# A change to a kernel

A Trainium2 kernel in raw Bass. Each change is traced through the code before it is run; then its result is given, and at the end why.

## The inputs

From the reference program:

~~~python
kernel_name = 'mk_conv_preact_d2_conv_nchw32_r2_8fecf5'
~~~

The reference program's inputs, by name, type and shape:

~~~text
x: float32 [8, 32, 192, 192]
L0_conv_w_off: float32 [64, 32, 3, 3]
L0_conv_b_off: float32 [64]
L0_conv_w_dcn: float32 [32, 32, 3, 3]
L0_conv_b_dcn: float32 [32]
L1_conv_w1: float32 [32, 64]
L1_conv_b1: float32 [64]
L1_conv_w2: float32 [64, 288]
L1_conv_b2: float32 [288]
~~~

## The kernel

This version passes the check below.

~~~python
from contextlib import ExitStack
import numpy as np
import concourse.bass as bass
from concourse import mybir
F32 = mybir.dt.float32
BF16 = mybir.dt.bfloat16
U16 = mybir.dt.uint16
ALU = mybir.AluOpType
ACT = mybir.ActivationFunctionType
AX = mybir.AxisListType
P = 128
C = 32
G = P // C
B, H, W = 8, 192, 192
HW = H * W
WP = W + 2
NB = 4
CHUNKS = H // (G * NB)
HALF = NB // 2
N = NB * W
NH = HALF * W
BLOCKS = H // G
HID = 64
EPS = 1e-5
CNT = HW // G
STILES = 8
SBLOCKS = BLOCKS // STILES
SW = SBLOCKS * W
XS, SS, CS = 3, 3, 4
ABOVE, MID, BELOW = 0, 1, 2
BANK = 512
K_AVG, K_EYE, K_CEN = slice(0, P), slice(P, P + C), slice(P + C, P + C + 6)
M_REL, M_SQ, M_LOC, V_SQ, V_LOC, DEV, DEV_SQ, V_ALL, V_EPS, D_STD = (
    slice(i, i + 1) for i in range(10))
C_XM, C_XV, C_OB, C_DB, C_YM, C_YV, C_HID, C_TAP, C_WB = 0, 1, 2, 4, 5, 6, 7, 8, 14
BANDS = [(g, o) for o in range(2) for g in range(G) if 0 <= g - o <= 2]
LOADED = 16 * (1 + 5 * len(BANDS) + 3 * G + 1)
X_STEPS, Y_STEPS = 9, 14
LERPS = 6
PADDED = 4
def x_dmas(j):
    return 3 + (j in (0, CHUNKS - 1))
def s_dmas(j):
    return 4 + (j % SS == SS - 1 and j != CHUNKS - 1) + (j % SS == 0 and j != 0)
def ring_total(b, j, slots, dmas):
    mine = range(j % slots, CHUNKS, slots)
    return b * (16 * sum(dmas(i) for i in mine)) + 16 * sum(dmas(i) for i in mine if i <= j)
def ring_before(b, j, slots, dmas):
    return ring_total(b, j, slots, dmas) - 16 * dmas(j)
def wait(eng, sem, value):
    if not isinstance(value, int) or value > 0:
        eng.wait_ge(sem, value)
def pads_set(b, j):
    return PADDED * b + (min(j, 2) + 1 if j < CHUNKS - 1 else PADDED)
def small_base(b):
    if isinstance(b, int):
        if b == 0:
            return 3
        if b == B:
            return 7 + 9 * (B - 2) + 6
    return (b - 1) * 9 + 7
def block_kernel(nc, x, w_off, b_off, w_dcn, b_dcn, w1, b1, w2, b2, consts, out):
    with ExitStack() as ctx:
        def sb(name, shape, dt=F32):
            return ctx.enter_context(nc.sbuf_tensor(name, shape, dt))
        def sem(name):
            return ctx.enter_context(nc.semaphore(name))
        xv = [sb(f"xv{s}", [P, 3, NB, WP]) for s in range(XS)]
        nb = [sb(f"nb{s}", [P, 3, NB, W]) for s in range(2)]
        du = [sb(f"du{s}", [P, NB, W]) for s in range(2)]
        dv = [sb(f"dv{s}", [P, NB, W]) for s in range(2)]
        mu = [sb(f"mu{s}", [P, NB, W], BF16) for s in range(2)]
        mv = [sb(f"mv{s}", [P, NB, W], BF16) for s in range(2)]
        sc = [sb(f"sc{s}", [P, NB, WP]) for s in range(2)]
        sa = sb("sa", [P, SS * NB, WP])
        sw = sb("sw", [P, SS * NB, WP])
        yc = [sb(f"yc{s}", [P, NB, W]) for s in range(CS)]
        ya = sb("ya", [P, BLOCKS, WP])
        yb = sb("yb", [P, BLOCKS, WP])
        ot = [sb(f"ot{s}", [P, NB, W]) for s in range(2)]
        st = [sb(f"st{s}", [P, SW]) for s in range(2)]
        junk = sb("junk", [P, N], BF16)
        wo = sb("wo", [P, 2, 3, 2 * C])
        wos = sb("wos", [P, 2, 3, 2 * C])
        wd = sb("wd", [P, 3, 2 * C])
        wds = sb("wds", [P, 3, 2 * C])
        wy = sb("wy", [P, 3, 2 * C])
        w1r = sb("w1r", [P, HID])
        w2r = sb("w2r", [HID, 6, P])
        b2r = sb("b2r", [P, 6])
        b1c = sb("b1c", [HID, 1])
        bo = sb("bo", [P, 2])
        bd = sb("bd", [P, 1])
        kc = sb("kc", [P, P + C + 6])
        zero = sb("zero", [P, 2 * WP])
        xs1 = sb("xs1", [P, STILES])
        xs2 = sb("xs2", [P, STILES])
        ys1 = sb("ys1", [P, 2 * CHUNKS])
        ys2 = sb("ys2", [P, CHUNKS])
        xn = sb("xn", [P, 16])
        yn = sb("yn", [P, 16])
        half = sb("half", [P, 1])
        npiv = sb("npiv", [P, 1])
        mx = sb("mx", [P, 1])
        vx = sb("vx", [P, 1])
        rx = sb("rx", [P, 1])
        nmx = sb("nmx", [P, 1])
        mxs = sb("mxs", [P, 1])
        mxp = sb("mxp", [P, 1])
        nmy = sb("nmy", [P, 1])
        my = sb("my", [P, 1])
        vy = sb("vy", [P, 1])
        ry = sb("ry", [P, 1])
        my_neg = sb("my_neg", [P, 1])
        pooled = sb("pooled", [P, 1])
        hid = sb("hid", [HID, 1])
        tapr = sb("tapr", [P, 6])
        tap = sb("tap", [P, 6])
        ob = sb("ob", [P, 2])
        db = sb("db", [P, 1])
        wb = sb("wb", [P, 1])
        z = ctx.enter_context(nc.psum_tensor("z", [P, 2, 2, BANK], F32))
        dc = ctx.enter_context(nc.psum_tensor("dc", [P, 2, BANK], F32))
        dw = ctx.enter_context(nc.psum_tensor("dw", [P, BANK], F32))
        sm = ctx.enter_context(nc.psum_tensor("sm", [P, BANK], F32))
        loaded = sem("loaded")
        cleared = sem("cleared")
        x_in = [sem(f"x_in{s}") for s in range(XS)]
        st_in = [sem(f"st_in{s}") for s in range(2)]
        y_in = [sem(f"y_in{s}") for s in range(CS)]
        s_sh = [sem(f"s_sh{s}") for s in range(SS)]
        y_sh = [sem(f"y_sh{s}") for s in range(CS)]
        o_out = [sem(f"o_out{s}") for s in range(2)]
        piv = sem("piv")
        centred = sem("centred")
        bo_half = sem("bo_half")
        st_used = sem("st_used")
        x_row = sem("x_row")
        y_row = sem("y_row")
        pads = sem("pads")
        off_mm = sem("off_mm")
        z_read = sem("z_read")
        mirror = sem("mirror")
        sided = sem("sided")
        prepped = sem("prepped")
        lerp = sem("lerp")
        x_free = sem("x_free")
        sampled = sem("sampled")
        dcn_mm = sem("dcn_mm")
        y_done = sem("y_done")
        y_sq = sem("y_sq")
        dw_mm = sem("dw_mm")
        o_done = sem("o_done")
        small = sem("small")
        small_rd = sem("small_rd")
        x_tot = sem("x_tot")
        y_tot = sem("y_tot")
        x_step = sem("x_step")
        y_step = sem("y_step")
        wo_ok = sem("wo_ok")
        wd_ok = sem("wd_ok")
        wy_ok = sem("wy_ok")
        mxs_ok = sem("mxs_ok")
        mxp_ok = sem("mxp_ok")
        nmy_ok = sem("nmy_ok")
        passed = sem("passed")
        block = ctx.enter_context(nc.Block())
        lines = x.rearrange("b h c w -> b (h c) w")
        lines_out = out.rearrange("b h c w -> b (h c) w")
        def blocks_of(t, b, first, count):
            return t[b, first:first + P * count, :].rearrange("(k p) w -> p k w", p=P)
        def wait_apart(eng, sem, value):
            if not isinstance(value, int):
                eng.wait_ge(sem, value)
                eng.sem_inc(passed, 1)
            elif value > 0:
                eng.wait_ge(sem, value)
        def cid(b, j):
            return b * CHUNKS + j
        def all_steps(eng, step):
            def image(b, last, own, nxt, prev, prev2):
                for j in range(last):
                    step(b, j, own, nxt, prev, prev2)
            image(0, CHUNKS, True, True, False, False)
            image(1, CHUNKS, True, True, True, False)
            with eng.Fori(2, B - 1) as b:
                image(b, CHUNKS, True, True, True, True)
            image(B - 1, CHUNKS, True, False, True, True)
            image(B, CHUNKS, False, False, True, True)
            image(B + 1, 2, False, False, False, True)
        def dw_at(b, j, prev, prev2):
            if j >= 2:
                return (b - 1, j - 2) if prev else None
            return (b - 2, CHUNKS - 2 + j) if prev2 else None
        def dcn_at(b, j, own, prev):
            if j >= 2:
                return [(b, j - 2)] if own else []
            if j == 0 and prev:
                return [(b - 1, CHUNKS - 2), (b - 1, CHUNKS - 1)]
            return []
        def y_at(b, j, own, prev):
            if j >= 3:
                return [(b, j - 3)] if own else []
            if j == 0 and prev:
                return [(b - 1, CHUNKS - 3)]
            if j == 1 and prev:
                return [(b - 1, CHUNKS - 2), (b - 1, CHUNKS - 1)]
            return []
        @block.sync
        def _(sp):
            def x_load(b, j):
                s, k = j % XS, j * NB
                n = cid(b, j)
                wait_apart(sp, x_free, n - XS + 1)
                pj = j - XS
                pb = b if pj >= 0 else b - 1
                if not (isinstance(pb, int) and pb < 0):
                    wait_apart(sp, y_in[pj % CS], ring_total(pb, pj % CHUNKS, CS, lambda i: 1))
                v, done = xv[s], x_in[s]
                for view in range(3):
                    line, k0, k1 = P * k + C * (view - 1), 0, NB
                    if j == 0 and view == ABOVE:
                        sp.dma_start(v[C:P, view, 0, 1:W + 1], lines[b, 0:P - C, :]).then_inc(done, 16)
                        k0 = 1
                    if j == CHUNKS - 1 and view == BELOW:
                        sp.dma_start(v[0:P - C, view, NB - 1, 1:W + 1], lines[b, H * C - P + C:H * C, :])\
                            .then_inc(done, 16)
                        k1 = NB - 1
                    sp.dma_start(v[:, view, k0:k1, 1:W + 1],
                                 blocks_of(lines, b, line + P * k0, k1 - k0)).then_inc(done, 16)
            def st_load(b, i):
                wait_apart(sp, st_used, b * STILES + i - 1)
                sp.dma_start(st[i % 2][:].rearrange("p (k w) -> p k w", w=W),
                             blocks_of(lines, b, P * SBLOCKS * i, SBLOCKS)).then_inc(st_in[i % 2], 16)
            def residual(b, j):
                s = j % CS
                n = cid(b, j)
                wait_apart(sp, x_in[j % XS], ring_total(b, j, XS, x_dmas))
                wait_apart(sp, y_sh[s], ring_before(b, j, CS, lambda i: 4))
                wait_apart(sp, y_sq, n - CS + 1)
                sp.dma_start(yc[s][:], xv[j % XS][:, MID, :, 1:W + 1]).then_inc(y_in[s], 16)
            def s_shift(b, j):
                n, s, k = cid(b, j), j % SS, (j % SS) * NB
                q, done = sc[j % 2], s_sh[j % SS]
                wait_apart(sp, sampled, n + 1)
                wait_apart(sp, dcn_mm, 2 * (n - 1))
                sp.dma_start(sa[C:P, k:k + NB, :], q[0:P - C, :, :]).then_inc(done, 16)
                sp.dma_start(sw[0:P - C, k:k + NB, :], q[C:P, :, :]).then_inc(done, 16)
                top, bottom = slice(0, C), slice(P - C, P)
                if s == SS - 1:
                    sp.dma_start(sa[top, k + 1:k + NB, :], q[bottom, 0:NB - 1, :]).then_inc(done, 16)
                    if j != CHUNKS - 1:
                        sp.dma_start(sa[top, 0:1, :], q[bottom, NB - 1:NB, :]).then_inc(done, 16)
                else:
                    sp.dma_start(sa[top, k + 1:k + NB + 1, :], q[bottom, :, :]).then_inc(done, 16)
                if s == 0:
                    sp.dma_start(sw[bottom, 0:NB - 1, :], q[top, 1:NB, :]).then_inc(done, 16)
                    if j != 0:
                        sp.dma_start(sw[bottom, SS * NB - 1:SS * NB, :], q[top, 0:1, :]).then_inc(done, 16)
                else:
                    sp.dma_start(sw[bottom, k - 1:k + NB - 1, :], q[top, :, :]).then_inc(done, 16)
            def y_shift(b, j):
                n, k, q, done = cid(b, j), j * NB, yc[j % CS], y_sh[j % CS]
                wait_apart(sp, y_done, 2 * (n + 1))
                nxt = j + 2 if j < CHUNKS - 1 else j + 1
                wait_apart(sp, dw_mm, 2 * (cid(b - 1, nxt)))
                sp.dma_start(ya[C:P, k:k + NB, 1:W + 1], q[0:P - C]).then_inc(done, 16)
                sp.dma_start(yb[0:P - C, k:k + NB, 1:W + 1], q[C:P]).then_inc(done, 16)
                top, bottom = slice(0, C), slice(P - C, P)
                m = NB - (j == CHUNKS - 1)
                sp.dma_start(ya[top, k + 1:k + 1 + m, 1:W + 1], q[bottom, 0:m]).then_inc(done, 16)
                m = int(j == 0)
                sp.dma_start(yb[bottom, k + m - 1:k + NB - 1, 1:W + 1], q[top, m:NB]).then_inc(done, 16)
            def store(b, j):
                n, s = cid(b, j), j % 2
                wait_apart(sp, o_done, 2 * (n + 1))
                sp.dma_start(blocks_of(lines_out, b, P * NB * j, NB), ot[s][:]).then_inc(o_out[s], 16)
            sp.dma_start(kc[:], consts).then_inc(loaded, 16)
            for i in range(2):
                st_load(0, i)
            sp.wait_ge(cleared, 4)
            for g, o in BANDS:
                c, m, t = slice(C * g, C * g + C), slice(C * o, C * o + C), slice(3 * o, 3 * o + 3)
                for i in range(2):
                    sp.dma_start(wo[c, i, :, m], w_off[g - o, i]).then_inc(loaded, 16)
                sp.dma_start(wd[c, :, m], w_dcn[g - o]).then_inc(loaded, 16)
                sp.dma_start(w2r[:, t, c], w2[g - o]).then_inc(loaded, 16)
                sp.dma_start(b2r[c, t], b2[g - o]).then_inc(loaded, 16)
            for g in range(G):
                c = slice(C * g, C * g + C)
                sp.dma_start(bo[c, :], b_off).then_inc(loaded, 16)
                sp.dma_start(bd[c, :], b_dcn).then_inc(loaded, 16)
                sp.dma_start(w1r[c, :], w1).then_inc(loaded, 16)
            sp.dma_start(b1c[:], b1).then_inc(loaded, 16)
            x_load(0, 0)
            for i in range(2, STILES):
                st_load(0, i)
            def step(b, j, own, nxt, prev, prev2):
                if own and j < CHUNKS - 1:
                    x_load(b, j + 1)
                if nxt and j == CHUNKS - 1:
                    x_load(b + 1, 0)
                if nxt and j < STILES:
                    st_load(b + 1, j)
                if own:
                    residual(b, j)
                before = dw_at(b, j - 1, prev, prev2) if j else (
                    (b - 2, CHUNKS - 3) if prev2 else None)
                if before:
                    store(*before)
                if j:
                    if own:
                        s_shift(b, j - 1)
                elif prev:
                    s_shift(b - 1, CHUNKS - 1)
                for y in y_at(b, j, own, prev):
                    y_shift(*y)
            all_steps(sp, step)
            store(B - 1, CHUNKS - 1)
            for s in range(2):
                sp.wait_ge(o_out[s], 16 * B * CHUNKS // 2)
        @block.tensor
        def _(pe):
            halves = (slice(0, 2 * C), slice(2 * C, P))
            def conv(acc, weights, above, below):
                for kx in range(3):
                    for m, view in zip(halves, (above, below)):
                        last = nc.tensor.matmul(acc[m, :], weights[:, kx, :], view[:, :, kx:kx + W],
                                                start=kx == 0, stop=kx == 2)
                return last
            def offsets(b, j, i):
                n, s = cid(b, j), j % XS
                if i == 0:
                    pe.wait_ge(x_in[s], ring_total(b, j, XS, x_dmas))
                    pe.wait_ge(pads, pads_set(b, j))
                    if j == 0:
                        pe.wait_ge(wo_ok, b + 1)
                wait(pe, z_read, 2 * (n - 1) + i + 1)
                for h in range(2):
                    k = slice(HALF * h, HALF * h + HALF)
                    last = conv(z[:, i, h, 0:NH], wos[:, i], xv[s][:, ABOVE, k, :], xv[s][:, BELOW, k, :])
                last.then_inc(off_mm, 1)
            def deform(b, j, h):
                n, k = cid(b, j), (j % SS) * NB + HALF * h
                if h == 0:
                    if j == 0:
                        pe.wait_ge(wd_ok, b + 1)
                    for i in (j - 1, j, j + 1):
                        if 0 <= i < CHUNKS:
                            pe.wait_ge(s_sh[i % SS], ring_total(b, i, SS, s_dmas))
                    pe.wait_ge(sampled, cid(b, min(j + 1, CHUNKS - 1)) + 1)
                wait(pe, y_done, 2 * (n - 1) + h + 1)
                conv(dc[:, h, 0:NH], wds, sa[:, k:k + HALF, :], sw[:, k:k + HALF, :]).then_inc(dcn_mm, 1)
            def depthwise(b, j, h):
                n, k = cid(b, j), j * NB + HALF * h
                if h == 0 and j == 0:
                    pe.wait_ge(wy_ok, b + 1)
                    for i in range(CHUNKS - CS, CHUNKS):
                        pe.wait_ge(y_sh[i % CS], ring_total(b, i, CS, lambda i: 4))
                wait(pe, o_done, 2 * n + h)
                conv(dw[:, 0:NH], wy, ya[:, k:k + HALF, :], yb[:, k:k + HALF, :]).then_inc(dw_mm, 1)
            def average(col, src, count):
                wait(pe, small_rd, count)
                nc.tensor.matmul(sm[:, col:col + 1], kc[:, K_AVG], src, start=True, stop=True)\
                    .then_inc(small, 1)
            def biases(cols, sets, mean, count):
                wait(pe, small_rd, count)
                for col, weights in zip(cols, sets):
                    for kx in range(3):
                        for m in halves:
                            last = nc.tensor.matmul(sm[m, col:col + 1], weights[:, kx, :], mean,
                                                    start=kx == 0, stop=kx == 2)
                last.then_inc(small, 1)
            pe.wait_ge(loaded, LOADED)
            def x_norm_mm(b, i, base):
                pe.wait_ge(x_step, X_STEPS * b + (1, 7)[i])
                average((C_XM, C_XV)[i], (xn[:, M_LOC], xn[:, V_ALL])[i], base + i)
            x_norm_mm(0, 0, 0)
            x_norm_mm(0, 1, 0)
            pe.wait_ge(wo_ok, 1)
            biases((C_OB, C_OB + 1), (wos[:, 0], wos[:, 1]), nmx[:], 2)
            def step(b, j, own, nxt, prev, prev2):
                base = small_base(b)
                k = 4 if prev else 0
                dwc, dcs = dw_at(b, j, prev, prev2), dcn_at(b, j, own, prev)
                if own:
                    offsets(b, j, 0)
                if j == 1 and prev:
                    pe.wait_ge(y_tot, b)
                    average(C_YM, yn[:, M_LOC], base)
                if j == 10 and nxt:
                    x_norm_mm(b + 1, 0, base + k + (2 if prev else 1))
                if own:
                    offsets(b, j, 1)
                if j == 1 and prev:
                    pe.wait_ge(y_step, Y_STEPS * (b - 1) + 7)
                    average(C_YV, yn[:, V_ALL], base + 1)
                if j == 10 and nxt:
                    x_norm_mm(b + 1, 1, base + k + (2 if prev else 1))
                if j == 2 and prev:
                    pe.wait_ge(wy_ok, b)
                    biases((C_WB,), (wy,), my_neg[:], base + 4 + (1 if own else 0))
                for h in range(2):
                    if dwc:
                        depthwise(*dwc, h)
                    if j == 1 and prev and h == 0:
                        pe.wait_ge(y_step, Y_STEPS * (b - 1) + 11)
                        wait(pe, small_rd, base + 2)
                        nc.tensor.matmul(sm[0:HID, C_HID:C_HID + 1], w1r[:], pooled[:],
                                         start=True, stop=True).then_inc(small, 1)
                    for d in dcs[:1]:
                        deform(*d, h)
                for d in dcs[1:]:
                    for h in range(2):
                        deform(*d, h)
                if j == 1 and prev:
                    pe.wait_ge(small_rd, base + 3)
                    for t in range(6):
                        last = nc.tensor.matmul(sm[:, C_TAP + t:C_TAP + t + 1], w2r[:, t, :], hid[:],
                                                start=True, stop=True)
                    last.then_inc(small, 1)
                if j == 1 and own:
                    pe.wait_ge(wd_ok, b + 1)
                    biases((C_DB,), (wds,), nmx[:], base + k)
                if j == CHUNKS - 1 and nxt:
                    pe.wait_ge(wo_ok, b + 2)
                    biases((C_OB, C_OB + 1), (wos[:, 0], wos[:, 1]), nmx[:],
                           base + k + (4 if prev else 3))
            all_steps(pe, step)
        @block.scalar
        def _(act):
            def offsets(b, j, i):
                n, s = cid(b, j), j % 2
                d, m = ((du, mu), (dv, mv))[i]
                act.wait_ge(off_mm, 2 * n + i + 1)
                wait(act, sampled, n - 1)
                nc.scalar.activation(d[s][:].rearrange("p (h k) w -> p h (k w)", h=2),
                                     z[:, i, :, 0:NH], ACT.Tanh, bias=ob[:, i:i + 1], scale=0.5)\
                    .then_inc(z_read, 1)
                act.wait_ge(z_read, 2 * n + i + 1)
                nc.scalar.activation(m[s][:], d[s][:], ACT.Relu, scale=-1.0).then_inc(prepped, 1)
                nc.scalar.activation(d[s][:], d[s][:], ACT.Abs, scale=0.5).then_inc(prepped, 1)
            def sides(b, j):
                n, s, v = cid(b, j), j % 2, xv[j % XS]
                act.wait_ge(x_in[j % XS], ring_total(b, j, XS, x_dmas))
                act.wait_ge(pads, pads_set(b, j))
                wait(act, sampled, n - 1)
                nc.scalar.activation(nb[s][:, :, :, 1:W], v[:, :, :, 1:W], ACT.Copy)
                nc.scalar.activation(nb[s][:, :, :, 0:1], v[:, :, :, 2:3], ACT.Copy).then_inc(sided, 1)
            def mirror_row(b, j):
                s, v = j % 2, xv[j % XS]
                q, k, to, of = ((slice(0, C), 0, ABOVE, BELOW) if j == 0 else
                                (slice(P - C, P), NB - 1, BELOW, ABOVE))
                act.wait_ge(sided, cid(b, j) + 1)
                nc.scalar.activation(v[q, to, k, 1:W + 1], v[q, of, k, 1:W + 1], ACT.Copy)
                nc.scalar.activation(nb[s][q, to, k, :], nb[s][q, of, k, :], ACT.Copy).then_inc(mirror, 1)
            def finish(b, j, h):
                n, s = cid(b, j), j % 2
                act.wait_ge(dw_mm, 2 * n + h + 1)
                if h == 0:
                    pj = j - 2
                    pb = b if pj >= 0 else b - 1
                    if not (isinstance(pb, int) and pb < 0):
                        act.wait_ge(o_out[s], ring_total(pb, pj % CHUNKS, 2, lambda i: 1))
                nc.scalar.activation(ot[s][:, HALF * h:HALF * h + HALF, :].rearrange("p k w -> p (k w)"),
                                     dw[:, 0:NH], ACT.Identity, bias=wb[:]).then_inc(o_done, 1)
            def x_sums(b, i):
                s = i % 2
                act.wait_ge(st_in[s], b * (16 * STILES // 2) + 16 * (i // 2 + 1))
                if i == 0:
                    act.wait_ge(piv, b + 1)
                nc.scalar.activation(st[s][:], st[s][:], ACT.Identity, bias=npiv[:],
                                     accum_out=xs1[:, i:i + 1]).then_inc(centred, 1)
                act.wait_ge(centred, b * STILES + i + 1)
                nc.scalar.activation(st[s][:], st[s][:], ACT.Square,
                                     accum_out=xs2[:, i:i + 1]).then_inc(st_used, 1)
            def y_square(b, j):
                n, s = cid(b, j), j % CS
                act.wait_ge(y_done, 2 * (n + 1))
                if j == 0:
                    act.wait_ge(x_step, X_STEPS * (b + 1))
                    if not (isinstance(b, int) and b == 0):
                        act.wait_ge(y_step, Y_STEPS * (b - 1) + 1)
                    nc.scalar.activation(nmy[:], nmx[:], ACT.Copy).then_inc(nmy_ok, 1)
                    act.wait_ge(nmy_ok, b + 1)
                wait(act, y_sq, n)
                nc.scalar.activation(junk[:], yc[s][:].rearrange("p k w -> p (k w)"), ACT.Square,
                                     bias=nmy[:], accum_out=ys2[:, j:j + 1]).then_inc(y_sq, 1)
            def totals(first, second, to_first, to_second, signal):
                nc.scalar.activation(first, first, ACT.Identity, scale=1.0 / CNT, accum_out=to_first)
                nc.scalar.activation(second, second, ACT.Identity, scale=1.0 / CNT,
                                     accum_out=to_second).then_inc(signal, 1)
            def x_totals(b):
                act.wait_ge(st_used, (b + 1) * STILES)
                totals(xs1[:], xs2[:], xn[:, M_REL], xn[:, V_SQ], x_tot)
            def y_totals(b):
                act.wait_ge(y_sq, (b + 1) * CHUNKS)
                totals(ys1[:], ys2[:], yn[:, M_LOC], yn[:, V_SQ], y_tot)
            def read(dst, src, count, func=ACT.Identity, **kw):
                act.wait_ge(small, count)
                nc.scalar.activation(dst, src, func, **kw).then_inc(small_rd, 1)
            def x_norm_read(i, count):
                read((mx, vx)[i][:], sm[:, (C_XM, C_XV)[i]:(C_XM, C_XV)[i] + 1], count)
            def off_bias(count):
                act.wait_ge(small, count)
                nc.scalar.activation(ob[:, 0:1], sm[:, C_OB:C_OB + 1], ACT.Identity, bias=bo[:, 0:1], scale=0.5)
                nc.scalar.activation(ob[:, 1:2], sm[:, C_OB + 1:C_OB + 2], ACT.Identity, bias=bo[:, 1:2],
                                     scale=0.5).then_inc(small_rd, 1)
                act.wait_ge(small_rd, count)
            act.wait_ge(loaded, LOADED)
            nc.scalar.activation(bo[:], bo[:], ACT.Copy, scale=0.5).then_inc(bo_half, 1)
            act.wait_ge(bo_half, 1)
            for i in range(STILES):
                x_sums(0, i)
            x_totals(0)
            x_norm_read(0, 1)
            x_norm_read(1, 2)
            off_bias(3)
            sides(0, 0)
            def step(b, j, own, nxt, prev, prev2):
                base = small_base(b)
                k = 4 if prev else 0
                dwc = dw_at(b, j, prev, prev2)
                if j == 1 and prev:
                    for y in y_at(b, j, own, prev):
                        y_square(*y)
                    y_totals(b - 1)
                    read(my[:], sm[:, C_YM:C_YM + 1], base + 1)
                if nxt and 0 < j <= STILES:
                    x_sums(b + 1, j - 1)
                    if j == STILES:
                        x_totals(b + 1)
                if j != 1:
                    for y in y_at(b, j, own, prev):
                        y_square(*y)
                if own:
                    offsets(b, j, 0)
                if j == 10 and nxt:
                    x_norm_read(0, base + k + (3 if prev else 2))
                if own:
                    offsets(b, j, 1)
                    if j in (0, CHUNKS - 1):
                        mirror_row(b, j)
                if j == 1 and prev:
                    read(vy[:], sm[:, C_YV:C_YV + 1], base + 2)
                if j == 10 and nxt:
                    x_norm_read(1, base + k + (4 if prev else 3))
                if j == 2 and prev:
                    read(wb[:], sm[:, C_WB:C_WB + 1], base + 5 + (1 if own else 0), bias=my[:])
                    act.wait_ge(small_rd, base + 5 + (1 if own else 0))
                if dwc:
                    finish(*dwc, 0)
                if j == 1 and prev:
                    read(hid[:], sm[0:HID, C_HID:C_HID + 1], base + 3, ACT.Relu, bias=b1c[:])
                if own and j < CHUNKS - 1:
                    sides(b, j + 1)
                elif nxt:
                    sides(b + 1, 0)
                if dwc:
                    finish(*dwc, 1)
                if j == 1 and prev:
                    read(tapr[:], sm[:, C_TAP:C_TAP + 6], base + 4)
                if j == 1 and own:
                    read(db[:], sm[:, C_DB:C_DB + 1], base + k + 1, bias=bd[:])
                if j == CHUNKS - 1 and nxt:
                    off_bias(base + k + (5 if prev else 4))
            all_steps(act, step)
        @block.vector
        def _(dve):
            def evacuate(b, j, h):
                n, s = cid(b, j), j % CS
                dve.wait_ge(dcn_mm, 2 * n + h + 1)
                if h == 0:
                    dve.wait_ge(y_in[s], ring_total(b, j, CS, lambda i: 1))
                    if j == 0:
                        dve.wait_ge(small_rd, small_base(b) + (1 if isinstance(b, int) and b == 0 else 5))
                        if not (isinstance(b, int) and b == 0):
                            dve.wait_ge(y_tot, b)
                y = yc[s][:, HALF * h:HALF * h + HALF, :].rearrange("p k w -> p (k w)")
                nc.vector.scalar_tensor_tensor(out=y, in0=dc[:, h, 0:NH], scalar=db[:], in1=y,
                                               op0=ALU.add, op1=ALU.add,
                                               accum_out=ys1[:, 2 * j + h:2 * j + h + 1])\
                    .then_inc(y_done, 1)
            def sample(b, j):
                n, s, v = cid(b, j), j % 2, xv[j % XS]
                at = n * LERPS
                q = nb[s]
                dve.wait_ge(sided, n + 1)
                wait_apart(dve, prepped, 4 * n + 1)
                if j in (0, CHUNKS - 1):
                    wait_apart(dve, mirror, 2 * b + 1 + (j > 0))
                m3 = mu[s][:].bitcast(U16).unsqueeze(1).to_broadcast([P, 3, NB, W])
                nc.vector.copy_predicated(q[:, :, :, 1:W - 1], m3[:, :, :, 1:W - 1],
                                          v[:, :, :, 3:W + 1]).then_inc(lerp, 1)
                m1 = mv[s][:].bitcast(U16)
                dve.wait_ge(lerp, at + 1)
                wait_apart(dve, prepped, 4 * n + 3)
                nc.vector.copy_predicated(v[:, ABOVE, :, 1:W + 1], m1, v[:, BELOW, :, 1:W + 1])
                nc.vector.copy_predicated(q[:, ABOVE], m1, q[:, BELOW]).then_inc(lerp, 1)
                pair = v[:, 0:2, :, 1:W + 1]
                u2 = du[s][:].unsqueeze(1).to_broadcast([P, 2, NB, W])
                dve.wait_ge(lerp, at + 2)
                nc.vector.tensor_tensor(q[:, 0:2], q[:, 0:2], pair, ALU.subtract).then_inc(lerp, 1)
                dve.wait_ge(lerp, at + 3)
                dve.wait_ge(prepped, 4 * n + 2)
                nc.vector.tensor_tensor(q[:, 0:2], q[:, 0:2], u2, ALU.mult).then_inc(lerp, 1)
                dve.wait_ge(lerp, at + 4)
                nc.vector.tensor_tensor(q[:, 0:2], q[:, 0:2], pair, ALU.add).then_inc(x_free, 1)
                dve.wait_ge(x_free, n + 1)
                nc.vector.tensor_tensor(q[:, 0], q[:, 0], q[:, 1], ALU.subtract).then_inc(lerp, 1)
                dve.wait_ge(lerp, at + 5)
                dve.wait_ge(prepped, 4 * n + 4)
                nc.vector.tensor_tensor(q[:, 0], q[:, 0], dv[s][:], ALU.mult).then_inc(lerp, 1)
                if j == 0:
                    nc.vector.tensor_copy(mxs[:], mx[:]).then_inc(mxs_ok, 1)
                    dve.wait_ge(mxs_ok, b + 1)
                pj = j - 2
                pb = b if pj >= 0 else b - 1
                if not (isinstance(pb, int) and pb < 0):
                    dve.wait_ge(s_sh[pj % CHUNKS % SS], ring_total(pb, pj % CHUNKS, SS, s_dmas))
                nc.vector.tensor_scalar(sc[s][:, :, 0:WP:WP - 1], zero[:, 0:2 * NB].rearrange(
                    "p (k e) -> p k e", e=2), mxs[:], None, ALU.add)
                if j == 0:
                    wait(dve, dcn_mm, 2 * (n - 2))
                    nc.vector.tensor_scalar(sa[0:C, 0, :], zero[0:C, 0:WP], mxs[0:C], None, ALU.add)
                if j == CHUNKS - 1:
                    dve.wait_ge(dcn_mm, 2 * (n - 2))
                    nc.vector.tensor_scalar(sw[P - C:P, SS * NB - 1, :], zero[P - C:P, 0:WP],
                                            mxs[P - C:P], None, ALU.add)
                dve.wait_ge(lerp, at + 6)
                nc.vector.tensor_tensor(sc[s][:, :, 1:W + 1], q[:, 0], q[:, 1], ALU.add)\
                    .then_inc(sampled, 1)
            dve.wait_ge(cleared, 6)
            def step(b, j, own, nxt, prev, prev2):
                if own:
                    sample(b, j)
                for d in dcn_at(b, j, own, prev):
                    for h in range(2):
                        evacuate(*d, h)
            all_steps(dve, step)
        @block.gpsimd
        def _(pool):
            ts, tt = nc.gpsimd.tensor_scalar, nc.gpsimd.tensor_tensor
            def pivot(b):
                wait_apart(pool, st_in[0], b * (16 * STILES // 2) + 16)
                ts(npiv[:], st[0][:, 0:1], -1.0, None, ALU.mult).then_inc(piv, 1)
            def x_norm(b, base):
                at = b * X_STEPS
                wait_apart(pool, x_tot, b + 1)
                tt(xn[:, M_LOC], xn[:, M_REL], npiv[:], ALU.subtract).then_inc(x_step, 1)
                tt(xn[:, M_SQ], xn[:, M_REL], xn[:, M_REL], ALU.mult).then_inc(x_step, 1)
                wait_apart(pool, x_step, at + 2)
                tt(xn[:, V_LOC], xn[:, V_SQ], xn[:, M_SQ], ALU.subtract).then_inc(x_step, 1)
                wait_apart(pool, small_rd, base + 1)
                ts(nmx[:], mx[:], -1.0, None, ALU.mult).then_inc(x_step, 1)
                wait_apart(pool, x_step, at + 4)
                tt(xn[:, DEV], xn[:, M_LOC], nmx[:], ALU.add).then_inc(x_step, 1)
                wait_apart(pool, x_step, at + 5)
                tt(xn[:, DEV_SQ], xn[:, DEV], xn[:, DEV], ALU.mult).then_inc(x_step, 1)
                wait_apart(pool, x_step, at + 6)
                tt(xn[:, V_ALL], xn[:, DEV_SQ], xn[:, V_LOC], ALU.add).then_inc(x_step, 1)
                wait_apart(pool, small_rd, base + 2)
                ts(xn[:, V_EPS], vx[:], EPS, None, ALU.add).then_inc(x_step, 1)
                wait_apart(pool, x_step, at + 8)
                tt(rx[:], xn[:, V_EPS], half[:], ALU.pow).then_inc(x_step, 1)
                wait_apart(pool, x_step, at + 9)
            def offset_weights(b):
                wait_apart(pool, off_mm, 2 * cid(b, 0))
                ts(wos[:], wo[:], rx[:], None, ALU.mult).then_inc(wo_ok, 1)
            def deform_weights(b):
                wait_apart(pool, dcn_mm, 2 * cid(b, 0))
                ts(wds[:], wd[:], rx[:], None, ALU.mult).then_inc(wd_ok, 1)
            def set_pads(b, j):
                n, v = cid(b, j), xv[j % XS]
                wait_apart(pool, off_mm, 2 * (n - XS + 1))
                if j == 0:
                    nc.gpsimd.tensor_copy(mxp[:], mx[:]).then_inc(mxp_ok, 1)
                    wait_apart(pool, mxp_ok, b + 1)
                if j in (0, CHUNKS - 1):
                    wait_apart(pool, x_free, n - XS + 1)
                    q, view, k = (slice(0, C), ABOVE, 0) if j == 0 else (slice(P - C, P), BELOW, NB - 1)
                    ts(v[q, view, k, 1:W + 1], zero[q, 0:W], mxp[q], None, ALU.add).then_inc(x_row, 1)
                    wait_apart(pool, x_row, 2 * b + (1 if j == 0 else 2))
                if j == CHUNKS - 1:
                    pool.sem_inc(pads, 1)
                    return
                for view in (ABOVE, BELOW):
                    last = ts(v[:, view, :, 0:WP:WP - 1],
                              zero[:, 0:2 * NB].rearrange("p (k e) -> p k e", e=2), mxp[:], None, ALU.add)
                last.then_inc(pads, 1)
            def y_norm(b, base):
                at = b * Y_STEPS
                wait_apart(pool, y_tot, b + 1)
                tt(yn[:, M_REL], yn[:, M_LOC], nmy[:], ALU.add).then_inc(y_step, 1)
                wait_apart(pool, y_step, at + 1)
                tt(yn[:, M_SQ], yn[:, M_REL], yn[:, M_REL], ALU.mult).then_inc(y_step, 1)
                wait_apart(pool, y_step, at + 2)
                tt(yn[:, V_LOC], yn[:, V_SQ], yn[:, M_SQ], ALU.subtract).then_inc(y_step, 1)
                wait_apart(pool, small_rd, base + 1)
                ts(my_neg[:], my[:], -1.0, None, ALU.mult).then_inc(y_step, 1)
                wait_apart(pool, y_step, at + 4)
                tt(yn[:, DEV], yn[:, M_LOC], my_neg[:], ALU.add).then_inc(y_step, 1)
                wait_apart(pool, y_step, at + 5)
                tt(yn[:, DEV_SQ], yn[:, DEV], yn[:, DEV], ALU.mult).then_inc(y_step, 1)
                wait_apart(pool, y_step, at + 6)
                tt(yn[:, V_ALL], yn[:, DEV_SQ], yn[:, V_LOC], ALU.add).then_inc(y_step, 1)
                wait_apart(pool, small_rd, base + 2)
                ts(yn[:, V_EPS], vy[:], EPS, None, ALU.add).then_inc(y_step, 1)
                wait_apart(pool, y_step, at + 8)
                tt(ry[:], yn[:, V_EPS], half[:], ALU.pow).then_inc(y_step, 1)
                wait_apart(pool, y_step, at + 9)
                tt(yn[:, D_STD], yn[:, DEV], ry[:], ALU.mult).then_inc(y_step, 1)
                wait_apart(pool, y_step, at + 10)
                ts(pooled[:], yn[:, D_STD], 1.0 / G, None, ALU.mult).then_inc(y_step, 1)
                wait_apart(pool, small_rd, base + 4)
                tt(tap[:], tapr[:], b2r[:], ALU.add).then_inc(y_step, 1)
                wait_apart(pool, y_step, at + 12)
                ts(tap[:], tap[:], ry[:], None, ALU.mult).then_inc(y_step, 1)
                wait_apart(pool, y_step, at + 13)
                tt(tap[:], tap[:], kc[:, K_CEN], ALU.add).then_inc(y_step, 1)
                wait_apart(pool, y_step, at + 14)
                wait_apart(pool, dw_mm, 2 * cid(b, 0))
                tt(wy[:].rearrange("p t (o c) -> p o t c", o=2),
                   kc[:, K_EYE].unsqueeze(1).unsqueeze(1).to_broadcast([P, 2, 3, C]),
                   tap[:].rearrange("p (o t) -> p o t", o=2).unsqueeze(3).to_broadcast([P, 2, 3, C]),
                   ALU.mult)
                edges = zero[:, 0:2 * BLOCKS].rearrange("p (k e) -> p k e", e=2)
                ts(ya[:, :, 0:WP:WP - 1], edges, my[:], None, ALU.add)
                ts(yb[:, :, 0:WP:WP - 1], edges, my[:], None, ALU.add).then_inc(y_row, 1)
                wait_apart(pool, y_row, 3 * b + 1)
                ts(ya[0:C, 0, 1:W + 1], zero[0:C, 0:W], my[0:C], None, ALU.add).then_inc(y_row, 1)
                wait_apart(pool, y_row, 3 * b + 2)
                q = slice(P - C, P)
                ts(yb[q, BLOCKS - 1, 1:W + 1], zero[q, 0:W], my[q], None, ALU.add).then_inc(y_row, 1)
                wait_apart(pool, y_row, 3 * b + 3)
                pool.sem_inc(wy_ok, 1)
            for tile in (wo, wd, w2r, b2r, zero):
                nc.gpsimd.memset(tile[:], 0.0).then_inc(cleared, 1)
            nc.gpsimd.memset(half[:], -0.5).then_inc(cleared, 1)
            pool.wait_ge(cleared, 6)
            pool.wait_ge(loaded, LOADED)
            pivot(0)
            x_norm(0, 0)
            set_pads(0, 0)
            offset_weights(0)
            def step(b, j, own, nxt, prev, prev2):
                base = small_base(b)
                if j == 0:
                    if nxt:
                        pivot(b + 1)
                    if own:
                        set_pads(b, 1)
                        set_pads(b, 2)
                        deform_weights(b)
                if j == 1 and prev:
                    y_norm(b - 1, base)
                if j == 9 and nxt:
                    x_norm(b + 1, base + (6 if prev else 1))
                if j == 10 and own:
                    set_pads(b, CHUNKS - 1)
                if j == 11 and nxt:
                    set_pads(b + 1, 0)
                    offset_weights(b + 1)
            all_steps(pool, step)
def kernel(x, L0_conv_w_off, L0_conv_b_off, L0_conv_w_dcn, L0_conv_b_dcn, L1_conv_w1, L1_conv_b1,
           L1_conv_w2, L1_conv_b2):
    import concourse.bacc as bacc
    from concourse.bass_utils import run_bass_kernel_spmd
    p = np.arange(P)
    consts = np.zeros((P, P + C + 6), np.float32)
    consts[:, K_AVG] = (p[:, None] % C // 2 == p[None, :] % C // 2) / (2.0 * G)
    consts[:, K_EYE] = p[:, None] % C == np.arange(C)[None, :]
    for o in range(2):
        consts[:, P + C + 3 * o + 1] = p // C - o == 1
    asc = np.ascontiguousarray
    arrays = {
        "x": asc(np.asarray(x).transpose(0, 2, 1, 3)),
        "w_off": asc(np.asarray(L0_conv_w_off).reshape(C, 2, C, 3, 3).transpose(3, 1, 2, 4, 0)),
        "b_off": asc(np.asarray(L0_conv_b_off).reshape(C, 2)),
        "w_dcn": asc(np.asarray(L0_conv_w_dcn).transpose(2, 1, 3, 0)),
        "b_dcn": asc(np.asarray(L0_conv_b_dcn).reshape(C, 1)),
        "w1": asc(L1_conv_w1),
        "b1": asc(np.asarray(L1_conv_b1).reshape(HID, 1)),
        "w2": asc(np.asarray(L1_conv_w2).reshape(HID, C, 3, 3).transpose(2, 0, 3, 1)),
        "b2": asc(np.asarray(L1_conv_b2).reshape(C, 3, 3).transpose(1, 0, 2)),
        "consts": consts,
    }
    nc = bacc.Bacc("TRN2", target_bir_lowering=False, num_devices=1)
    maps = {f"in_{name}": a for name, a in arrays.items()}
    args = [nc.dram_tensor(name, a.shape, mybir.dt.from_np(a.dtype), kind="ExternalInput").ap()
            for name, a in maps.items()]
    out = nc.dram_tensor("out", (B, H, C, W), F32, kind="ExternalOutput").ap()
    block_kernel(nc, *args, out)
    got = run_bass_kernel_spmd(nc, [maps], core_ids=[0]).results[0]["out"]
    return asc(np.asarray(got).transpose(0, 2, 1, 3))
~~~

## The check

Each version is built for the chip and then run in the instruction-level simulator with its race detector on. The run must end, and the outputs must be finite and agree with the reference within bounds. A version can fail by a data race, a semaphore race, a deadlock, NaN or inf, wrong values, a read of memory that it has not written, or a refusal by the build. The simulator fills memory that was never written with NaN and refuses most reads of bytes that still belong to an earlier tile.

## Change 1, to the kernel above

~~~diff
--- before.py
+++ after.py
@@ -121,8 +121,8 @@
         wb = sb("wb", [P, 1])
         z = ctx.enter_context(nc.psum_tensor("z", [P, 2, 2, BANK], F32))
         dc = ctx.enter_context(nc.psum_tensor("dc", [P, 2, BANK], F32))
-        dw = ctx.enter_context(nc.psum_tensor("dw", [P, BANK], F32))
-        sm = ctx.enter_context(nc.psum_tensor("sm", [P, BANK], F32))
+        dw = ctx.enter_context(nc.psum_tensor("dw", [P, 2, BANK], F32))
+        sm = dw[:, 0, NH:BANK]
         loaded = sem("loaded")
         cleared = sem("cleared")
         x_in = [sem(f"x_in{s}") for s in range(XS)]
@@ -357,8 +357,8 @@
                     pe.wait_ge(wy_ok, b + 1)
                     for i in range(CHUNKS - CS, CHUNKS):
                         pe.wait_ge(y_sh[i % CS], ring_total(b, i, CS, lambda i: 4))
-                wait(pe, o_done, 2 * n + h)
-                conv(dw[:, 0:NH], wy, ya[:, k:k + HALF, :], yb[:, k:k + HALF, :]).then_inc(dw_mm, 1)
+                wait(pe, o_done, 2 * (n - 1) + h + 1)
+                conv(dw[:, h, 0:NH], wy, ya[:, k:k + HALF, :], yb[:, k:k + HALF, :]).then_inc(dw_mm, 1)
             def average(col, src, count):
                 wait(pe, small_rd, count)
                 nc.tensor.matmul(sm[:, col:col + 1], kc[:, K_AVG], src, start=True, stop=True)\
@@ -400,6 +400,10 @@
                 if j == 2 and prev:
                     pe.wait_ge(wy_ok, b)
                     biases((C_WB,), (wy,), my_neg[:], base + 4 + (1 if own else 0))
+                if j == 0:
+                    for h in range(2):
+                        for d in dcs[:1]:
+                            deform(*d, h)
                 for h in range(2):
                     if dwc:
                         depthwise(*dwc, h)
@@ -408,9 +412,7 @@
                         wait(pe, small_rd, base + 2)
                         nc.tensor.matmul(sm[0:HID, C_HID:C_HID + 1], w1r[:], pooled[:],
                                          start=True, stop=True).then_inc(small, 1)
-                    for d in dcs[:1]:
-                        deform(*d, h)
-                for d in dcs[1:]:
+                for d in dcs[j == 0:]:
                     for h in range(2):
                         deform(*d, h)
                 if j == 1 and prev:
@@ -439,6 +441,8 @@
                     .then_inc(z_read, 1)
                 act.wait_ge(z_read, 2 * n + i + 1)
                 nc.scalar.activation(m[s][:], d[s][:], ACT.Relu, scale=-1.0).then_inc(prepped, 1)
+                if i == 1 and j in (0, CHUNKS - 1):
+                    mirror_row(b, j)
                 nc.scalar.activation(d[s][:], d[s][:], ACT.Abs, scale=0.5).then_inc(prepped, 1)
             def sides(b, j):
                 n, s, v = cid(b, j), j % 2, xv[j % XS]
@@ -448,12 +452,10 @@
                 nc.scalar.activation(nb[s][:, :, :, 1:W], v[:, :, :, 1:W], ACT.Copy)
                 nc.scalar.activation(nb[s][:, :, :, 0:1], v[:, :, :, 2:3], ACT.Copy).then_inc(sided, 1)
             def mirror_row(b, j):
-                s, v = j % 2, xv[j % XS]
-                q, k, to, of = ((slice(0, C), 0, ABOVE, BELOW) if j == 0 else
-                                (slice(P - C, P), NB - 1, BELOW, ABOVE))
-                act.wait_ge(sided, cid(b, j) + 1)
-                nc.scalar.activation(v[q, to, k, 1:W + 1], v[q, of, k, 1:W + 1], ACT.Copy)
-                nc.scalar.activation(nb[s][q, to, k, :], nb[s][q, of, k, :], ACT.Copy).then_inc(mirror, 1)
+                q, k = (slice(0, C), 0) if j == 0 else (slice(P - C, P), NB - 1)
+                act.wait_ge(prepped, 4 * cid(b, j) + 3)
+                kw = dict(func=ACT.Identity, bias=half[q]) if j == 0 else dict(func=ACT.Copy)
+                nc.scalar.activation(out=mv[j % 2][q, k, :], in_=zero[q, 0:W], **kw).then_inc(mirror, 1)
             def finish(b, j, h):
                 n, s = cid(b, j), j % 2
                 act.wait_ge(dw_mm, 2 * n + h + 1)
@@ -463,7 +465,7 @@
                     if not (isinstance(pb, int) and pb < 0):
                         act.wait_ge(o_out[s], ring_total(pb, pj % CHUNKS, 2, lambda i: 1))
                 nc.scalar.activation(ot[s][:, HALF * h:HALF * h + HALF, :].rearrange("p k w -> p (k w)"),
-                                     dw[:, 0:NH], ACT.Identity, bias=wb[:]).then_inc(o_done, 1)
+                                     dw[:, h, 0:NH], ACT.Identity, bias=wb[:]).then_inc(o_done, 1)
             def x_sums(b, i):
                 s = i % 2
                 act.wait_ge(st_in[s], b * (16 * STILES // 2) + 16 * (i // 2 + 1))
@@ -539,8 +541,6 @@
                     x_norm_read(0, base + k + (3 if prev else 2))
                 if own:
                     offsets(b, j, 1)
-                    if j in (0, CHUNKS - 1):
-                        mirror_row(b, j)
                 if j == 1 and prev:
                     read(vy[:], sm[:, C_YV:C_YV + 1], base + 2)
                 if j == 10 and nxt:
@@ -581,20 +581,23 @@
                                                op0=ALU.add, op1=ALU.add,
                                                accum_out=ys1[:, 2 * j + h:2 * j + h + 1])\
                     .then_inc(y_done, 1)
-            def sample(b, j):
+            def sample(b, j, early):
                 n, s, v = cid(b, j), j % 2, xv[j % XS]
                 at = n * LERPS
                 q = nb[s]
                 dve.wait_ge(sided, n + 1)
                 wait_apart(dve, prepped, 4 * n + 1)
-                if j in (0, CHUNKS - 1):
-                    wait_apart(dve, mirror, 2 * b + 1 + (j > 0))
                 m3 = mu[s][:].bitcast(U16).unsqueeze(1).to_broadcast([P, 3, NB, W])
                 nc.vector.copy_predicated(q[:, :, :, 1:W - 1], m3[:, :, :, 1:W - 1],
                                           v[:, :, :, 3:W + 1]).then_inc(lerp, 1)
+                for d in early:
+                    for h in range(2):
+                        evacuate(*d, h)
                 m1 = mv[s][:].bitcast(U16)
                 dve.wait_ge(lerp, at + 1)
                 wait_apart(dve, prepped, 4 * n + 3)
+                if j in (0, CHUNKS - 1):
+                    wait_apart(dve, mirror, 2 * b + 1 + (j > 0))
                 nc.vector.copy_predicated(v[:, ABOVE, :, 1:W + 1], m1, v[:, BELOW, :, 1:W + 1])
                 nc.vector.copy_predicated(q[:, ABOVE], m1, q[:, BELOW]).then_inc(lerp, 1)
                 pair = v[:, 0:2, :, 1:W + 1]
@@ -632,9 +635,11 @@
                     .then_inc(sampled, 1)
             dve.wait_ge(cleared, 6)
             def step(b, j, own, nxt, prev, prev2):
+                dcs = dcn_at(b, j, own, prev)
+                early = dcs[:1] if own and j == 0 else []
                 if own:
-                    sample(b, j)
-                for d in dcn_at(b, j, own, prev):
+                    sample(b, j, early)
+                for d in dcs[len(early):]:
                     for h in range(2):
                         evacuate(*d, h)
             all_steps(dve, step)
~~~

### Trace

1. Hunks in order.
 - PSUM: `dw` grows to two banks; `sm` becomes `dw[:, 0, NH:BANK]`, columns 384..511 of dw's bank 0.
 - `depthwise`: output `dw[:, h, 0:NH]`, wait `o_done` 2(n-1)+h+1 in place of 2n+h.
 - PE step: at j == 0 the first deform runs before depthwise; otherwise deforms follow both depthwise halves.
 - ACT `offsets`: `mirror_row` is called between Relu and Abs of i == 1.
 - `mirror_row`: writes one row of the mask `mv` instead of copying rows of `xv` and `nb`; the wait moves from `sided` to `prepped`.
 - `finish`: reads `dw[:, h, 0:NH]`. The old `mirror_row` call is removed.
 - DVE: `sample` takes `early`, evacuates after its first copy, and waits on `mirror` later.

2. Space and shapes. Banks: z 4, dc 2, dw 2, total 8 of 8. NH = 2*192 = 384, so `sm` has 128 columns; the highest used is C_WB = 14. Slices such as `sm[m, col:col+1]` stay within bank 0. Each matmul output stays in one bank. This fits.

3. Does sharing a bank break accumulation through `start`? The Trainium skill's PSUM page says that a first matmul clears written-bits over the whole bank in its quadrants, not the data. PE runs matmuls in program order, and each `conv`, `average` and `biases` group completes before another group in those quadrants begins. The two halves in `conv` and `biases` are separate quadrants. No open group loses its bits, and values already in `sm` survive.

4. Mask edit, values. For j = 0 the old code copied BELOW into ABOVE on the edge row. Now `mv` there is `Identity(0 + half)` = -0.5, nonzero in its 16 bits, so `copy_predicated(v[:, ABOVE...], m1, v[:, BELOW...])` and the same copy on `q` give BELOW. For j = 11 the mask is 0, so ABOVE stays, which equals the old mirrored choice. The edge row of `xv` holds `mxp` from `set_pads`, and `nb` is finite through `sides`. Results agree.

5. Mask edit, order. Per chunk `prepped` counts Relu 1, Abs 2, Relu 3, Abs 4. `mirror_row` waits 4n+3, just after the Relu that wrote `mv`. DVE then waits `mirror` 2b+1 or 2b+2 before reading `m1`. An earlier reader of the slot is covered by `wait(act, sampled, n - 1)`. `half` and `zero` are set before Pool's `cleared >= 6`, which precedes the norm chain that ACT's first `off_bias` needs. Operands start at partition 0 or 96 and are SBUF on ACT, so they are legal. Closed.

6. Could the early evacuation deadlock? At (b,0), DVE stops in `evacuate(b-1,10)` for `dcn_mm`. PE has offsets(b,0,0) and (b,0,1) before that deform; they need `z_read` of the previous chunk and pads already issued by Pool. The deform needs `sampled` of (b-1,11), finished in the prior DVE step, and `s_sh` of 9, 10, 11. SP issues `s_shift(b-1, 11)` in step 0 behind x_load(b,1), needing `x_free` 12b-1, and `residual(b,0)`, needing `y_sq` 12b-3; these are met by step 10 and step 11 work. For b = 0 `dcs` is empty; for b = B `own` is false, so `early` is empty. `dcs[j == 0:]` takes index 1 or 0. No cycle arises, and `y_done` keeps its order.

7. The new `o_done` wait: depthwise n, half 0 needs 2n-1, meaning finish(n-1,0), the last reader of `dw[:, 0, 0:NH]`. Half 1 needs 2n, finish(n-1,1). The data columns are protected. For n = 0 half 0 the value is -1 and the wait is skipped, correctly.

8. Is ACT's read of `sm` ordered against PE's write of `dw[:, 0]`, now one bank? First trip: b = 1, j = 2. PE issues `biases((C_WB,), (wy,), my_neg[:], ...)`, which increments `small`. ACT then does `read(wb[:], sm[:, C_WB:C_WB + 1], base + 5 + 1, bias=my[:])`. Here `base` is `small_base(1)` = 7, so the read waits `small` 13. The next PE work is `depthwise(0, 0, 0)`: it waits `wy_ok` 1, already met before the biases, `y_sh` of chunks 8..11, and no `o_done`. Nothing there waits `small_rd` 13. So PE may write columns 0..383 of bank 0, on all quadrants, while ACT reads column 398 of that bank.

9. Can another wait close it indirectly? `y_sh` reaches back to DVE and SP work: the last shift (0,11) is tied to `y_done` and `dw_mm`, not to the ACT read at step 2. `finish` does come after ACT's read, but PE does not wait for that finish until the next chunk. The two accesses remain unordered.

10. The reverse direction: step b = 1, j = 10. PE runs `x_norm_mm(2, 0, ...)`, writing `sm`, after depthwise(0,7) in step 9. ACT's `finish(0,7,0)` reads `dw[:, 0, 0:NH]`, possibly held by `o_out`. PE's waits are `x_step`, from `x_totals` at ACT step 8, and `small_rd`; offsets waits `z_read` of chunk 9, which ACT issues before that finish. None covers it. A middle trip, j = 1 with b = 2, repeats the pattern: `average(C_YV, ...)` is followed by depthwise(0,11,0), whose `o_done` wait says nothing about `read(vy[:], ...)`.

11. Why the earlier code was free of this: `sm` had its own bank and every writer of it waited `small_rd`; the `dw` bank had its `o_done` 2n+h wait. Merging them leaves neither wait covering the other region. The PSUM page says that TensorE writing and ScalarE reading one bank and quadrant together collide even at disjoint columns, without arbitration.

12. Weighing. The mask, early evacuation and accumulation all close. The bank sharing leaves several unordered PE/ACT pairs, the first in image 1 at j = 2. Values could come out right if timing happens to separate them, but ordering is absent. The forecast is a PSUM bank conflict reported as a data race; the remaining doubt is whether disjoint columns in one bank are reported.

Verdict before the run: it fails with a data race (chance of passing: 23 in 100).

### Result

The version failed with a data race.

~~~text
PsumBankConflict: PSUM bank conflict (core 0): Activation READ(dw) and the earlier PE WRITE(dw) both use PSUM bank 6, partitions 0-31, and nothing orders them: the earlier instruction is PE instruction #564 and engine Activation is only synchronized with PE instructions through #559.
Prior Instruction I-2540 :  PE Matmult out=[dt.float32@dw_set:[[1024, 64], [1, 384]]] in=[dt.float32@ya_set+2:[[9312, 128], [194, 2], [1, 192]], dt.float32@wy_set+128:[[192, 128], [1, 64]]] start_tensor_calc=False stop_tensor_calc=True tile_size=(128, 64) tile_position=(0, 0) 
Current Instruction I-5666 : ACT Activation wait:S[small]>=13 out=[dt.float32@wb_set:[[1, 128], [1, 1]]] in=[dt.float32@dw_set+398:[[1024, 128], [1, 1]], dt.float32@my_set:[[1, 128], [1, 1]], 1, 0] func=ActivationFunctionType.Identity  update:S[small_rd]++1
~~~

## Trying a fix

Steps 8 and 10 found it: the message pairs the `wb` read at `small` 13 with a 384-column `depthwise` matmul in bank 6. The repair must order both directions: `small_rd` before half 0, and `o_done` before `sm` writes, including the j = 1, 10 and 11 places.

~~~diff
--- before.py
+++ after.py
@@ -386,4 +386,8 @@
                 if own:
                     offsets(b, j, 0)
+                if j in (1, 10):
+                    before = dw_at(b, j - 1, prev, prev2)
+                    if before:
+                        pe.wait_ge(o_done, 2 * cid(*before) + 1)
                 if j == 1 and prev:
                     pe.wait_ge(y_tot, b)
@@ -405,4 +409,7 @@
                         for d in dcs[:1]:
                             deform(*d, h)
+                if dwc and prev and (j < 3 or (j == 10 and nxt)):
+                    reads = (0, 2, 5 + (1 if own else 0))[j] if j < 3 else 8
+                    pe.wait_ge(small_rd, base + reads)
                 for h in range(2):
                     if dwc:
@@ -410,4 +417,6 @@
                     if j == 1 and prev and h == 0:
                         pe.wait_ge(y_step, Y_STEPS * (b - 1) + 11)
+                        if dwc:
+                            pe.wait_ge(o_done, 2 * cid(*dwc) + 1)
                         wait(pe, small_rd, base + 2)
                         nc.tensor.matmul(sm[0:HID, C_HID:C_HID + 1], w1r[:], pooled[:],
@@ -426,4 +435,6 @@
                     biases((C_DB,), (wds,), nmx[:], base + k)
                 if j == CHUNKS - 1 and nxt:
+                    if dwc:
+                        pe.wait_ge(o_done, 2 * cid(*dwc) + 1)
                     pe.wait_ge(wo_ok, b + 2)
                     biases((C_OB, C_OB + 1), (wos[:, 0], wos[:, 1]), nmx[:],
~~~

Every switch of PE between `sm` and `dw[:, 0]` now waits for the ACT read of the other region, while `dw` keeps both banks. In ACT's program each awaited read stands before anything that needs PE's later work, so no cycle is seen. The risks are a miscounted `small_rd`, mainly around images B - 1 to B + 1, extra register-valued waits on PE, and a fault that the first one hid. The counts agree at those images, which favours a pass. Chance of passing: 80 in 100.

The patched version passed the check.

The run confirms that the waits let `sm` stay in `dw`'s bank 0 and that no deadlock or wrong count follows; the patched version was not run on a chip. The patch cures the fault and keeps the two `dw` banks, the early evacuation and the mask edit. It gives up the overlap of half 0 of `depthwise` with pending `sm` reads, and of some `sm` matmuls with `finish` of half 0. No run tested each wait alone.

## Why change 1 failed

The rule comes from the Trainium skill's PSUM page and from the message: two engines on one bank and quadrant must be ordered, even at disjoint columns. Before the change the same missing wait was harmless, because `sm` had its own bank.

A chip would be harmed if the accesses overlap: the page says they collide without arbitration, and the read can return wrong data.

The trace in hindsight. The forecast was right. Step 8 decided it, with the exact pair and `small` 13; step 9 excluded an indirect order.

Step 11 is false in "every writer of it waited `small_rd`": the first, `x_norm_mm(0, 0, 0)`, has count 0, which `wait` skips. Nothing had been read by then, so the conclusion stands. Step 9 is false where it ties the shift (0,11) to `dw_mm`: the count is `2 * (cid(-1, 12))`, which is 0, so `wait_apart` skips that wait. The shift is held by `y_done`, and neither semaphore would order the ACT read, so its conclusion stands too.

The result settles step 12's doubt: column 398 against 0 to 383 is reported. Step 10's later pairs also follow from the code but are not in the message; the patched version orders them as well, though no run showed them alone. The mask edit closed in steps 4 and 5 and the early evacuation closed in step 6 remain in the patched version, and its pass is consistent with those steps.

To carry over. When a small PSUM region is moved into the unused columns of another tensor's bank, recheck each engine's accesses to either region against every other engine's accesses to the other region, reads included, by bank and quadrant, because waits that protect each region's own columns need not order the cross pairs.
